# A change to a kernel

A Trainium2 kernel in raw Bass. Each change is traced through the code before it is run; then its result is given, and at the end why.

## The inputs

From the reference program:

~~~python
kernel_name = 'mk_seq_preln_d1_jaxref_r4_938cf9'
~~~

The reference program's inputs, by name, type and shape:

~~~text
L0_attn_hidden_states: float32 [8, 512, 512]
L0_attn_wq_a: float32 [384, 512]
L0_attn_q_norm_w: float32 [384]
L0_attn_wq_b: float32 [3072, 384]
L0_attn_wkv_a: float32 [192, 512]
L0_attn_kv_norm_w: float32 [128]
L0_attn_wkv_b: float32 [4096, 128]
L0_attn_wo: float32 [512, 2048]
L0_ffn_gate_w: float32 [512, 1536]
L0_ffn_up_w: float32 [512, 1536]
L0_ffn_down_w: float32 [1536, 512]
L0_ffn_gate_scale: float32 [1536]
L0_ffn_up_scale: float32 [1536]
L0_ffn_down_scale: float32 [512]
~~~

## The kernel

This version passes the check below. Parts that the changes do not touch are left out, as marked.

~~~python
from contextlib import ExitStack
import concourse.bass as bass
import numpy as np
from concourse import mybir
F32 = mybir.dt.float32
F16 = mybir.dt.float16
F8 = mybir.dt.float8e4
I32 = mybir.dt.int32
U16 = mybir.dt.uint16
ALU = mybir.AluOpType
ACT = mybir.ActivationFunctionType
AX_X = mybir.AxisListType.X
P = 128
B, S, H = 8, 512, 512
NH = 16
# ... lines 16 to 19 left out
NT = S // P
# ... lines 21 to 23 left out
HR = DR // 2
# ... lines 25 to 29 left out
KS = 2.0**6
SQ = 2.0**6
VS = 2.0**8
# ... lines 33 to 50 left out
def ffn_made(c):
# ... lines 52 to 57 stand in the diff
RSQRT_MAGIC = 0x5F3759DF
RSQRT_OPS = 9
RMS_N = RSQRT_OPS
def build(nc, x, w_a, w_pe, w_nope, w_k, w_v, w_o, norm_cols, kv_norm_row, w_ffn,
          gate_scale, up_scale, down_scale, ident_d, cos_d, sin_d, out):
    ctx = ExitStack()
    with ctx:
        def sb(name, shape, dt):
            return ctx.enter_context(nc.sbuf_tensor(name, shape, dt))
        def sem(name):
            return ctx.enter_context(nc.semaphore(name))
# ... lines 69 to 71 left out
        WVO = sb("WVO", [P, NH, 2, H], F16)
# ... lines 73 to 92 left out
        esum = sb("esum", [P, 2, NT], F32)
        dsum = sb("dsum", [P, NT], F32)
        rden = sb("rden", [P, NT], F32)
# ... lines 96 to 98 left out
        def carve(at, dt, *shape):
            size = {F32: 4, F16: 2, F8: 1, U16: 2}[dt]
            n = int(np.prod(shape))
            assert at % 4 == 0 and n * size % 4 == 0 and at + n * size <= ARENA_B, (at, shape)
            v = arena[:, at // 4:(at + n * size) // 4]
            if dt is not F32:
                v = v.bitcast(dt)
            if len(shape) == 1:
                return v
            names = "abcde"[:len(shape)]
            return v.rearrange(f"p ({' '.join(names)}) -> p {' '.join(names)}",
                               **{c: s for c, s in zip(names, shape)})
# ... lines 111 to 126 left out
        o_misc = take(6656)
# ... lines 128 to 132 left out
        KN, KPE = KRAW[:, :, 0:KL], KRAW[:, :, KL:KL + DR]
# ... lines 134 to 159 left out
        XR = carve(o_xr, F32, NT, H)
        XN = carve(o_xn, F32, NT, H)
        XT1 = carve(o_xn, F16, 2, NT, NK, P)
# ... lines 163 to 168 stand in the diff
        g_o = WVO.rearrange("p h a n -> p (h a n)").bitcast(F32).rearrange("p (h n) -> p h n", h=NH)
# ... lines 170 to 182 left out
        bank = [ctx.enter_context(nc.psum_tensor(f"bank{i}", [P, 512], F32)) for i in range(4, 8)]
        SC = ctx.enter_context(nc.psum_tensor("scores", [P, 4, 512], F32))
        BQ, BC, BO, BT = bank
        OBANK = (BO, BT, BC, BO)
        OBANK_END = (BO, BT, BC, BQ)
        VBANK_END = ((BQ[:, :], BC[:, :]), (SC[:, 0], SC[:, 1]))
        RBANK = (BO[:, :], BT[:, :])
        SETUP_KBANK = (BQ, BT, BC, BO)
# ... lines 191 to 196 stand in the diff
            "ld_id", "ld_const", "ld_ncol", "ld_a", "ld_pe", "ld_k", "ld_v", "ld_x", "ld_res", "ld_dsc",
            "stored", "turn", "c_cols", "k_scaled", "ab_psum", "vo_psum", "w_hi", "w_lo", "ab_cp", "ab_hi", "ab_lo",
# ... lines 199 to 202 left out
            "qpp", "rot4", "rot", "qpeh", "qpel",
# ... lines 204 to 214 stand in the diff
        class Chain:
            def __init__(self, eng, name, base):
                self.eng, self.sem, self.base, self.n = eng, s[name], base, 0
            def add(self, ins):
                self.n += 1
                ins.then_inc(self.sem, 1)
            def wait(self):
                self.eng.wait_ge(self.sem, self.base + self.n)
# ... lines 223 to 225 left out
        def tile(t):
            return slice(t * P, (t + 1) * P)
# ... lines 228 to 248 left out
        N_A, N_PE, N_AB, N_AB_FIRST = NK, NQ, NH // 4 * NQ, NQ
        N_W = N_A + N_PE + N_AB_FIRST
# ... lines 251 to 260 left out
        def _(sp):
# ... lines 262 to 286 left out
                sp.sem_inc(s["turn"])
# ... lines 288 to 291 left out
                sp.sem_inc(s["turn"])
# ... lines 293 to 297 left out
                sp.sem_inc(s["turn"])
# ... lines 299 to 324 left out
            def turn_input(b, p, stg):
                sp.wait_ge(s["xs"], (b + 1) * 2 * NT)
                for half in range(2):
                    two = slice(2 * half, 2 * half + 2)
                    sp.sem_inc(s["turn"])
                    sp.dma_start_transpose(XT1[:, p, two].rearrange("p t k q -> p (t k) q"),
                                           stg[:, p, two, :].rearrange("p t h -> p (t h)")).then_inc(s["xt1"], 16)
            def query_rows(a, half):
                two = slice(2 * half, 2 * half + 2)
                for p, made in enumerate(("qsh", "qsl")):
                    sp.wait_ge(s[made], a * NT + 2 * half + 2)
                    sp.sem_inc(s["turn"])
                    sp.dma_start_transpose(QT[:, p, two].rearrange("p t k q -> p (t k) q"),
                                           query_halves(a)[:, p, two, :].rearrange("p t n -> p (t n)")).then_inc(qt_t[half], 16)
            def key_rows(a):
                sp.wait_ge(s["kvh"], a + 1)
                sp.wait_ge(s["kvl"], a + 1)
                sp.sem_inc(s["turn"])
                sp.dma_start_transpose(KT.rearrange("p a (t q) -> p (a t) q", t=NT),
                                       KV.rearrange("p a t k -> p (a t k)")).then_inc(s["kt_t"], 16)
                sp.wait_ge(s["kph"], a * 2 + 2)
# ... lines 346 to 352 stand in the diff
                    if i == 6:
                        sp.wait_ge(s["qpel"], (b + 1) * N_ROT)
# ... lines 355 to 360 stand in the diff
                    if i == (2 if first else 1) and not last:
                        next_input(b)
                    if i in (11, 12) and not last:
# ... lines 364 to 369 stand in the diff
                    sp.wait_ge(s["qkv"], 2 * 2 * NT)
                    for c in range(NC_HEADS, NC_HEADS + 4):
                        weight_chunk(c)
                if not last:
# ... lines 374 to 383 left out
                    sp.wait_ge(s["qpel"], (b + 1) * N_ROT + NT)
# ... lines 385 to 392 left out
                if last:
                    sp.wait_ge(s["stored"], B * 16 * NT)
# ... lines 395 to 403 left out
            sp.dma_start(XR, x[0].rearrange("(t p) d -> p t d", p=P)).then_inc(s["ld_res"], 16)
# ... lines 405 to 408 left out
            rope_rows(1, 1)
# ... lines 410 to 417 stand in the diff
        def _(pe):
# ... lines 419 to 515 left out
            def absorb(h, g):
                if not (isinstance(g, int) and g == 0):
                    pe.wait_ge(s["qal"], g)
                if isinstance(h, int):
                    w = lambda p, j: WAB[:, p, h, tile(j)]
                else:
                    w = lambda p, j: WAB[:, p, :, :].rearrange("p h n -> p (h n)")[:, bass.ds(h * QL + j * P, P)]
                for j in range(NQ):
                    m = mul3(pe, BQ[:, :], lambda p: w(p, j), lambda p: QT[:, p, :, j, :], j == 0, j == NQ - 1)
                m.then_inc(s["qap"], 1)
            def scores(b, pair, par):
                g = b * NH + pair * 2 + par
                pe.wait_ge(s["qal"], g + 1)
                pe.wait_ge(q1_t[par], (b * (NH // 2) + pair + 1) * 16)
# ... lines 530 to 538 left out
                for t in range(NT):
                    dst = SC[:, t, :]
                    pe.matmul(dst, lhsT=Q1[:, par, tile(t)], rhs=KA[:, :], start=False, stop=False)
# ... lines 542 to 548 stand in the diff
                for j in range(NT):
                    pe.matmul(dst[:, :], lhsT=KV[:, 0, j, :], rhs=PT[:, par, 0, :, j, :], start=(j == 0), stop=False)
                    pe.matmul(dst[:, :], lhsT=KV[:, 1, j, :], rhs=PT[:, par, 0, :, j, :], start=False, stop=False)
                    m = pe.matmul(dst[:, :], lhsT=KV[:, 0, j, :], rhs=PT[:, par, 1, :, j, :], start=False,
                                  stop=(j == NT - 1))
                m.then_inc(s["ctp"], 1)
            def values_by_halves(b, par, dsts, ready=(), halves=range(2)):
                for half in halves:
                    pe.wait_ge(p_t[par][half], (b + 1) * (NH // 2) * 32)
                    if half < len(ready):
                        pe.wait_ge(*ready[half])
                    cols, two = slice(2 * half * P, 2 * half * P + 2 * P), slice(2 * half, 2 * half + 2)
                    for j in range(NT):
                        for m, (p, q) in enumerate(((0, 0), (1, 0), (0, 1))):
                            r = pe.matmul(dsts[half][:, cols], lhsT=KV[:, p, j, :], rhs=PT[:, par, q, two, j, :],
                                          start=(j == 0 and m == 0), stop=(j == NT - 1 and m == 2))
                    r.then_inc(s["ctp"], 1)
# ... lines 566 to 568 left out
            def end_project_out(b, k, half):
                h = NH - 2 + k
                for t in (2 * half, 2 * half + 1):
                    if t % 2 == 0:
                        n = b * N_CT + NH - 2 + 2 * k + t // 2 + 1
                        pe.wait_ge(s["cth"], n)
                        pe.wait_ge(s["ctl"], n)
                    pe.wait_ge(s["outr"], (b * NH + NH - 2) * NT + (t + 1 if k else 0))
                    mul3(pe, OBANK_END[t][:, :], lambda p: CT[:, p, tile(t)], lambda p: WVO[:, h, p, :], True,
                         True).then_inc(s["outp"], 1)
            def end_of_attention(b):
# ... lines 580 to 589 stand in the diff
                end_project_out(b, 0, 1)
# ... lines 591 to 593 left out
            def project_out(b, pair, par):
# ... lines 595 to 599 left out
                final = isinstance(h, int) and h == NH - 1
                n = b * N_CT + h + 1
                for t in range(NT):
                    if t == 0:
                        pe.wait_ge(s["cth"], n)
                        pe.wait_ge(s["ctl"], n)
                    if t == 2 and final:
                        pe.wait_ge(s["cth"], n + 1)
                        pe.wait_ge(s["ctl"], n + 1)
# ... lines 609 to 614 stand in the diff
                if weights:
                    output_weights(pair * 2 + par)
                scores(b, pair, par)
                if not first:
                    values(b, *before(pair, par))
                if weights and (pair * 2 + par + 2) % 4 == 0:
                    pe.wait_ge(s["ab_lo"], (pair * 2 + par + 2) // 4 * NQ)
                if ahead:
                    absorb(pair * 2 + par + 2, b * NH + pair * 2 + par + 2)
                if not first:
                    project_out(b, *before(pair, par))
            def attention(b, last, first):
                base = b * NH
                if first:
                    pe.wait_ge(s["w_lo"], SETUP_N)
# ... lines 630 to 633 left out
                scores(b, 0, 0)
# ... lines 635 to 642 stand in the diff
                    with pe.Fori(1, NH // 2 - 1) as pair:
                        head_step(b, pair, 0)
# ... lines 645 to 648 left out
                final = NH // 2 - 1
# ... lines 650 to 654 left out
                values(b, final - 1, 1)
                lat = (b + 1) * (2 * NT)
# ... lines 657 to 668 stand in the diff
                pe.wait_ge(s["ph"], ph + 2)
# ... lines 670 to 678 left out
                pe.wait_ge(s["outr"], ph + 2)
# ... lines 680 to 776 left out
            def batch(b, last, first=False):
                attention(b, last, first)
                ffn(b, last, first)
# ... lines 780 to 790 left out
        def _(act):
# ... lines 792 to 829 left out
            def x_hi(u, tiles=range(NT)):
# ... lines 831 to 893 left out
            def qa_hi(g, par):
                act.wait_ge(s["qap"], g + 1)
                act.activation(QA[:, par, 0, :], BQ[:, :], ACT.Copy, scale=QDOWN).then_inc(s["qah"], 1)
            def probs(g, par, first):
                for t in range(NT):
                    act.wait_ge(s["shift"], NT * g + t + 1)
                    if not first and t % 2 == 0:
                        act.wait_ge(s["pl"], 2 * g - 1 + t // 2)
                    act.activation(P32[:, t, :], SC[:, t, :], ACT.Exp, scale=EXP_SCALE, bias=shift[:, t:t + 1],
                                   accum_out=esum[:, par, t:t + 1]).then_inc(s["ex"], 1)
                    act.activation(PH[:, par, t, :], SC[:, t, :], ACT.Exp, scale=EXP_SCALE,
                                   bias=shift[:, t:t + 1]).then_inc(s["ph"], 1)
            def head_step(i, base, par, chunk=None, weights=False):
                g = base + i
                if weights:
                    output_hi(i)
                probs(g, par, False)
                if chunk is not None:
# ... lines 912 to 921 stand in the diff
                if first:
                    rot_hi(b, N_ROT_FFN + 1)
                    probs(base + 1, 1, False)
                    rot_hi(b, N_ROT_FFN + 2)
                else:
# ... lines 927 to 948 stand in the diff
                        round_rest(chunk_of(i))
                    if not last:
                        latent(b + 1, k)
# ... lines 952 to 957 stand in the diff
                for i in range(2, 2 * NT - 2):
# ... lines 959 to 963 left out
            def ffn(b, last, first):
# ... lines 965 to 968 left out
                def fused_hi(c):
# ... lines 970 to 972 left out
                    act.activation(FU[:, c % 4, 0, :], FT[:, c % 2, :], ACT.Copy).then_inc(s["fh"], 1)
# ... lines 974 to 979 left out
                for c in range(NF):
# ... lines 981 to 995 left out
                    if chunk is not None:
                        round_rest(chunk)
# ... lines 998 to 1005 stand in the diff
                act.activation(WA[:, 0, k, :], g_a[:, k, :], ACT.Copy, scale=WS).then_inc(s["w_hi"], 1)
            x_hi(0)
# ... lines 1008 to 1023 left out
            act.wait_ge(s["c_cols"], 4)
# ... lines 1025 to 1032 stand in the diff
        def _(dve):
            def split_lo(dst, src, scale, hi):
                return dve.scalar_tensor_tensor(out=dst, in0=src, scalar=scale, in1=hi, op0=ALU.mult, op1=ALU.subtract)
            def weights_lo(n, src, dst, scale):
                dve.wait_ge(s["w_hi"], n + 1)
                split_lo(dst(1), src, scale, dst(0)).then_inc(s["w_lo"], 1)
# ... lines 1039 to 1100 left out
            def x_lo(u, tiles=range(NT)):
# ... lines 1102 to 1106 left out
            def next_norm(b, part):
# ... lines 1108 to 1148 left out
            def rot_products(a, n, src):
# ... lines 1150 to 1153 left out
                pair = src.rearrange("p (h d two) -> p h d two", d=HR, two=2)
# ... lines 1155 to 1159 left out
            def rot_lo(a, n):
                half, t = n // NT, n % NT
                heads = slice(half * 8, half * 8 + 8)
                dve.wait_ge(s["qpeh"], a * N_ROT + n + 1)
                hi, lo = (slice(DR * o, DR * o + DR) for o in (t % 2, 1 - t % 2))
                dve.tensor_tensor(QPE[:, heads, t, lo], rot_buf(a, n).rearrange("p (h d) -> p h d", h=NH // 2),
                                  QPE[:, heads, t, hi], ALU.subtract).then_inc(s["qpel"], 1)
# ... lines 1167 to 1198 left out
            def qa_lo(g, par):
                dve.wait_ge(s["qah"], g + 1)
                split_lo(QA[:, par, 1, :], BQ[:, :], QDOWN, QA[:, par, 0, :]).then_inc(s["qal"], 1)
            def maxima(g):
                for t in range(NT):
                    dve.wait_ge(s["sp"], NT * g + t + 1)
                    dve.tensor_reduce(mx[:, t:t + 1], SC[:, t, :], AX_X, ALU.max).then_inc(s["mxr"], 1)
                    dve.wait_ge(s["mxr"], NT * g + t + 1)
                    dve.tensor_scalar(shift[:, t:t + 1], mx[:, t:t + 1], -EXP_SCALE, LN_BOOST, ALU.mult,
                                      ALU.add).then_inc(s["shift"], 1)
# ... lines 1209 to 1215 stand in the diff
                dve.tensor_scalar(CT[:, 0, cols], src[:, cols], CS, None, ALU.mult).then_inc(s["cth"], 1)
                dve.wait_ge(s["cth"], n + 1)
                split_lo(CT[:, 1, cols], src[:, cols], CS, CT[:, 0, cols]).then_inc(s["ctl"], 1)
            def add_out(g, t, banks=OBANK, by=rden):
                if t == 0:
                    dve.wait_ge(s["rden"], g + 1)
# ... lines 1222 to 1227 stand in the diff
                    round_chunk(chunk)
                maxima(g)
# ... lines 1230 to 1232 left out
                if part in (0, 1, 2):
                    next_norm(b, part)
                context(n - 1, slice(0, S))
# ... lines 1236 to 1242 stand in the diff
                    qa_lo(g + 2, par)
                if part in (2, 3):
# ... lines 1245 to 1248 left out
            def attention(b, last, first):
                base = b * NH
# ... lines 1251 to 1256 left out
                rot_products(b, N_ROT_FFN + 2, RBANK[N_ROT_FFN % 2])
# ... lines 1258 to 1270 stand in the diff
                g, u, n = b * NH + NH - 1, b + 1, b * N_CT + NH - 1
# ... lines 1272 to 1275 left out
                def stats(t):
                    dve.wait_ge(s["outr"], g * NT + t + 1)
                    ch.add(dve.bn_stats(bn[:, t, :], XR[:, t, :]))
                def norm(half):
# ... lines 1280 to 1285 left out
                    if half == 0:
# ... lines 1287 to 1297 stand in the diff
                for t in range(2):
# ... lines 1299 to 1317 left out
            def last_of_attention(b, first):
                g, u, n = b * NH + NH - 1, b + 1, b * N_CT + NH - 1
# ... lines 1320 to 1339 stand in the diff
                if first:
# ... lines 1341 to 1344 left out
                for t in range(NT):
                    add_out(g, t)
                    dve.wait_ge(s["outr"], g * NT + t + 1)
# ... lines 1348 to 1409 left out
            def batch(b, last, first=False):
                attention(b, last, first)
                if last:
                    end_of_attention(b)
                else:
                    last_of_attention(b, first)
                ffn(b, last, first)
# ... lines 1417 to 1436 left out
        def _(pool):
# ... lines 1438 to 1445 left out
            def keys_rotate(a):
                pool.wait_ge(s["lat"], (a + 1) * 2 * NT)
                kc = Chain(pool, "k_chain", a * 6)
                pair = KPE.rearrange("p t (d two) -> p t d two", two=2)
# ... lines 1450 to 1475 left out
            def absorbed_rest(m):
# ... lines 1477 to 1479 left out
                pool.tensor_tensor(dst(1), by_head(WST[:, m % 4, :]), dst(0), ALU.subtract).then_inc(s["ab_lo"], 1)
            def next_norm(b, t, stg):
                n = b * 2 * NT + 2 * t
                if t == 0:
                    pool.wait_ge(s["ln1_chain"], (b + 1) * (9 + RSQRT_OPS))
                    pool.sem_inc(s["turn"])
                pool.tensor_scalar(XN[:, t, :], XN[:, t, :], mv[:, t, 0:1], rs_x[:, t:t + 1], ALU.subtract,
                                   ALU.mult).then_inc(s["x32"], 1)
                pool.wait_ge(s["x32"], b * NT + t + 1)
                pool.sem_inc(s["turn"])
# ... lines 1490 to 1496 stand in the diff
                rotate(b, N_ROT_FFN)
                start = 7
# ... lines 1499 to 1504 stand in the diff
                    if first and 1 <= i < NC_HEADS - 1:
# ... lines 1506 to 1510 left out
            def ffn(b, last, first):
                if not last:
                    keys_rotate(b + 1)
                for c in range(NF):
# ... lines 1515 to 1520 left out
                    pool.tensor_tensor(FU[:, c % 4, 1, :], FT[:, c % 2, :], FU[:, c % 4, 0, :],
                                       ALU.subtract).then_inc(s["fl"], 1)
                    if 0 <= n < N_ROT_FFN and not last:
                        rotate(b + 1, n)
# ... lines 1525 to 1532 stand in the diff
# ... lines 1533 to 1541 left out
            rotate(0, 3)
# ... lines 1543 to 1550 stand in the diff
    inv = 1.0 / 10000.0 ** (np.arange(0, DR, 2, dtype=np.float32) / DR)
# ... lines 1552 to 1565 left out
        args.append(nc.dram_tensor(name, a.shape, mybir.dt.from_np(a.dtype), kind="ExternalInput").ap())
# ... lines 1567 to 1591 left out
~~~

## The check

Each version is built for the chip and then run in the instruction-level simulator with its race detector on. The run must end, and the outputs must be finite and agree with the reference within bounds. A version can fail by a data race, a semaphore race, a deadlock, NaN or inf, wrong values, a read of memory that it has not written, or a refusal by the build. The simulator fills memory that was never written with NaN and refuses most reads of bytes that still belong to an earlier tile.

## Change 1, to the kernel above

~~~diff
--- before.py
+++ after.py
@@ -52,6 +52,16 @@
     return ffn_chunk(c - 1) if c >= 1 else NC_HEADS - 1
 LATENTS = [("q", 0), ("k", 0), ("k", 1), ("q", 1), ("q", 2), ("k", 2), ("q", 3), ("k", 3)]
 N_CT = NH + 1
+B_PLAIN = 2
+N_DUO = NH // 2 - 1
+HB = H // 2
+N_BLK = 7
+W_B11, W_B21, W_T1, W_T2, W_T3, W_T4, W_B22 = range(N_BLK)
+N_EARLY = 4
+X_E1, X_O1, X_O2, X_S3, X_S1, X_S2, X_S4 = range(N_BLK)
+EARLY = [(X_E1, W_B11, 0, True), (X_S1, W_T1, 1, True), (X_O1, W_B21, 2, True), (X_S2, W_T2, 0, False)]
+LATE = [(X_S3, W_T3, 0, False), (X_S4, W_B22, 1, False), (X_O2, W_T4, 2, True)]
+ADDS = [(0, 0, 0), (1, 1, 1), (2, 0, 0), (0, 0, 1), (0, 1, 0), (0, 1, 1), (1, 0, 1), (2, 1, 0)]
 CHUNK_ROT = 5
 N_ROT = 2 * NT
 N_ROT_FFN = 5
@@ -163,6 +173,18 @@
         STG = carve(o_xt, F16, 2, NT, H)
         STG_FIRST = WFF[:, 3 * NK * FF - 2 * NT * H:].rearrange("p (a t h) -> p a t h", a=2, t=NT)
         assert at[0] <= ARENA_B, at[0]
+        duo = WVO.rearrange("p h a n -> p (h a n)")
+        n_blk = N_BLK * HB
+        WB = duo[:, 0:2 * n_blk].rearrange("p (a m n) -> p a m n", a=2, m=N_BLK)
+        X32 = duo[:, 2 * n_blk:4 * n_blk].bitcast(F32).rearrange("p (m n) -> p m n", m=N_BLK)
+        XP = [duo[:, (4 + 2 * q) * n_blk:(6 + 2 * q) * n_blk].rearrange("p (a m n) -> p a m n", a=2, m=N_BLK)
+              for q in range(2)]
+        assert 8 * n_blk == 2 * N_DUO * 2 * H
+        T32 = carve(o_misc, F32, 4, HB)
+        ROW = carve(o_misc, F32, 2, S)
+        rden_duo = sb("rden_duo", [P, 2, NT], F32)
+        w_duo = nc.dram_tensor("w_duo", (N_DUO, P, 2, N_BLK, HB), F16, kind="Internal").ap()
+        rows_d = nc.dram_tensor("rden_rows", (2, S), F32, kind="Internal").ap()
         wff32 = WFF[:, :].bitcast(F32)
         g_a = wff32[:, 0:NK * NA].rearrange("p (k n) -> p k n", k=NK)
         g_pe = carve(o_pt, F32, NQ, NH * DR)
@@ -191,6 +213,7 @@
         KBANK = (SC[:, 0], SC[:, 1], SC[:, 3], BO)
         QBANK = (BQ, BQ, SC[:, 2], BT)
         VBANK_LAST = (BQ, BC)
+        DBANK = (BO, BT, BC)
         def any_bank(n):
             return SC[:, n, :] if n < 4 else bank[n - 4][:, :]
         s = {n: sem(n) for n in (
@@ -204,11 +227,13 @@
             "lat", "qap", "qah", "qal", "mxr", "shift",
             "sp", "ex", "ph", "pl", "den", "rden", "ctp", "cth", "ctl", "outp", "outr",
             "gu", "th", "gt", "ft", "fh", "fl", "dn", "yt", "yo", "yv",
+            "t_plain", "t_sum", "t_hi", "t_lo", "t_out", "row_out", "x_hi", "x_sum", "x_lo", "w_early", "w_late",
         )}
         f_ld = [sem(f"f_ld{i}") for i in range(2)]
         qt_t = [sem(f"qt_t{half}") for half in range(2)]
         q1_t = [sem(f"q1_t{i}") for i in range(2)]
         p_t = [[sem(f"p_t{i}{h}") for h in range(2)] for i in range(2)]
+        row_in = [sem(f"row_in{par}") for par in range(2)]
         ld_x0 = [sem(f"ld_x0{t}") for t in range(NT)]
         ld_nope = [sem(f"ld_nope{q}") for q in range(4)]
         ld_o = [sem(f"ld_o{q}") for q in range(4)]
@@ -346,7 +371,33 @@
                 sp.wait_ge(s["kpl"], a + 1)
                 sp.sem_inc(s["turn"])
                 sp.dma_start_transpose(KAB.rearrange("p a (t q) -> p (a t) q", t=NT), KPE2).then_inc(s["kt_t"], 16)
-            def batch(b, last, first=False):
+            def plain_blocks(j):
+                if j == 0:
+                    sp.wait_ge(s["w_lo"], N_W + NH)
+                for h, n, m in ((0, 0, W_B11), (1, 0, W_B21), (1, 1, W_B22)):
+                    sp.dma_start(w_duo[j, :, :, m], WVO[:, 2 * j + h, :, n * HB:(n + 1) * HB]).then_inc(s["t_plain"], 16)
+            def sums_of_blocks(j):
+                sp.wait_ge(s["t_lo"], j + 1)
+                sp.dma_start(w_duo[j, :, :, W_T1:W_T1 + 4], WVO[:, 2 * j:2 * j + 2].rearrange(
+                    "p h a (m n) -> p h (a m) n", m=2)).then_inc(s["t_out"], 16)
+            def early_blocks(b, j):
+                if j == 0:
+                    sp.wait_ge(s["t_out"], 16 * N_DUO)
+                    sp.wait_ge(s["outp"], b * (NH * NT))
+                else:
+                    sp.wait_ge(s["outp"], b * (NH * NT) + 8 * (j - 1) + N_EARLY)
+                sp.dma_start(WB[:, :, 0:N_EARLY], w_duo[j, :, :, 0:N_EARLY]).then_inc(s["w_early"], 16)
+            def late_blocks(b, j):
+                if j > 0:
+                    sp.wait_ge(s["outp"], b * (NH * NT) + 8 * j)
+                sp.dma_start(WB[:, :, N_EARLY:], w_duo[j, :, :, N_EARLY:]).then_inc(s["w_late"], 16)
+            def row_of_head(b, i):
+                sp.wait_ge(s["rden"], b * NH + i + 1)
+                sp.dma_start(rows_d[i % 2].rearrange("(t p) -> p t", p=P), rden_duo[:, i % 2],
+                             allow_slow_non_contiguous=True).then_inc(s["row_out"], 16)
+                sp.wait_ge(s["row_out"], (b - B_PLAIN) * (16 * 2 * N_DUO) + 16 * (i + 1))
+                sp.dma_start(ROW[:, i % 2], rows_d[i % 2:i % 2 + 1].broadcast_to((P, S))).then_inc(row_in[i % 2], 16)
+            def batch(b, last, first=False, plain=False):
                 base = b * NH
                 stg = STG_FIRST if first else STG
                 for i in range(NH):
@@ -355,6 +406,21 @@
                     if i == 1:
                         sp.wait_ge(s["rot"], (b + 1) * 2 * N_ROT)
                     head(i, base, i % 2, ahead=i < NH - 2, first=first)
+                    if not plain:
+                        if i < 2 * N_DUO:
+                            row_of_head(b, i)
+                        if i == 0:
+                            early_blocks(b, 0)
+                            late_blocks(b, 0)
+                        elif i >= 4 and i % 2 == 0:
+                            early_blocks(b, i // 2 - 1)
+                        elif i >= 5:
+                            late_blocks(b, i // 2 - 1)
+                    elif not first:
+                        if i < N_DUO:
+                            plain_blocks(i)
+                        if i >= 4 and i % 2 == 0:
+                            sums_of_blocks(i // 2 - 2)
                     if i == 0 and not first:
                         sp.wait_ge(s["stored"], b * (16 * NT))
                         sp.dma_start(XR, xb[bass.ds(b, 1)].rearrange("a p t d -> (a p) t d")).then_inc(s["ld_res"], 16)
@@ -364,6 +430,8 @@
                         turn_input(b, i - 11, stg)
                     if first and 1 <= i <= NC_HEADS - 2:
                         weight_chunk(chunk_of(i) + 2)
+                if plain and not first:
+                    sums_of_blocks(N_DUO - 1)
                 sp.wait_ge(s["ctp"], (b + 1) * N_CT)
                 sp.dma_start(DSC, down_scale.rearrange("(a d) -> a d", a=1).broadcast_to((P, H))).then_inc(s["ld_dsc"], 16)
                 if first:
@@ -410,8 +478,9 @@
             output_matrix(1)
             output_matrix(2)
             output_matrix(3)
-            batch(0, False, first=True)
-            with sp.Fori(1, B - 1) as b:
+            batch(0, False, first=True, plain=True)
+            batch(1, False, plain=True)
+            with sp.Fori(B_PLAIN, B - 1) as b:
                 batch(b, False)
             batch(B - 1, True)
         @block.tensor
@@ -542,7 +611,11 @@
                     mul3(pe, dst, lambda p: QA[:, par, p, tile(t)], lambda p: KT[:, p, :], False, True).then_inc(s["sp"], 1)
             def values(b, pair, par, dst=BC):
                 g, n = b * NH + pair * 2 + par, b * N_CT + pair * 2 + par
-                if not (isinstance(g, int) and g == 0 or dst is BQ):
+                if b >= B_PLAIN and dst is BC:
+                    h = pair * 2 + par
+                    pe.wait_ge(s["cth"], n)
+                    pe.wait_ge(s["outr"], b * (NH * NT) + (0 if h < 3 else 8 * ((h - 3) // 2) + (3 if h % 2 else 8)))
+                elif not (isinstance(g, int) and g == 0 or dst is BQ):
                     pe.wait_ge(s["outr"], g * NT)
                 for half in range(2):
                     pe.wait_ge(p_t[par][half], (b * (NH // 2) + pair + 1) * 32)
@@ -580,10 +653,12 @@
                 final = NH // 2 - 1
                 scores(b, final, 0)
                 values(b, final - 1, 1)
+                duo_late(b, N_DUO - 2)
                 scores(b, final, 1)
-                project_out(b, final - 1, 1)
+                duo_early(b, N_DUO - 1)
+                duo_late(b, N_DUO - 1)
                 ph = (b * NH + NH - 1) * NT
-                values_by_halves(b, 0, VBANK_END[0], ((s["qal"], b * NH + NH), (s["outr"], (b * NH + NH - 2) * NT - 1)))
+                values_by_halves(b, 0, VBANK_END[0], ((s["qal"], b * NH + NH), (s["outr"], (b * NH + NH - 2) * NT)))
                 last = ((s["ph"], ph + 1), (s["ph"], ph + 2))
                 end_project_out(b, 0, 0)
                 values_by_halves(b, 1, VBANK_END[1], last, (0,))
@@ -609,6 +684,44 @@
                     if t == 3:
                         pe.wait_ge(s["outr"], g * NT + 1)
                     mul3(pe, OBANK[t][:, :], lambda p: CT[:, p, tile(t)], w, True, True).then_inc(s["outp"], 1)
+            def duo_product(j, x, w, k, start):
+                for t in range(2):
+                    dst = DBANK[k][:, t * HB:(t + 1) * HB]
+                    for m, (p, q) in enumerate(((0, 0), (0, 1), (1, 0))):
+                        r = pe.matmul(dst, lhsT=XP[j % 2][:, p, x, tile(t)], rhs=WB[:, q, w, :],
+                                      start=(start and t == 0 and m == 0), stop=(m == 2), skip_group_check=True)
+                return r
+            def duo_early(b, j):
+                n, base = (b - B_PLAIN) * N_DUO + j + 1, b * (NH * NT) + 8 * j
+                pe.wait_ge(s["w_early"], 16 * n)
+                pe.wait_ge(s["ctl"], b * N_CT + 2 * j + 2)
+                pe.wait_ge(s["outr"], base)
+                for k, (x, w, bk, start) in enumerate(EARLY):
+                    if x == X_S1:
+                        pe.wait_ge(s["x_lo"], n)
+                    if x == X_O1:
+                        pe.wait_ge(s["cth"], b * N_CT + 2 * j + 3)
+                    if x == X_S2:
+                        pe.wait_ge(s["outr"], base + 1)
+                    duo_product(j, x, w, bk, start).then_inc(s["outp"], 1)
+            def duo_late(b, j):
+                n, base = (b - B_PLAIN) * N_DUO + j + 1, b * (NH * NT) + 8 * j
+                pe.wait_ge(s["w_late"], 16 * n)
+                pe.wait_ge(s["outr"], base + 4)
+                for k, (x, w, bk, start) in enumerate(LATE):
+                    if x == X_O2 and 2 * j + 4 < NH:
+                        pe.wait_ge(s["cth"], b * N_CT + 2 * j + 4)
+                    duo_product(j, x, w, bk, start).then_inc(s["outp"], 2 if x == X_S3 else 1)
+            def duo_step(b, i, ahead=True):
+                pair, par = i // 2, i % 2
+                scores(b, pair, par)
+                values(b, *before(pair, par))
+                if ahead:
+                    absorb(i + 2, b * NH + i + 2)
+                if i >= 3 and i % 2:
+                    duo_early(b, (i - 3) // 2)
+                elif i >= 4:
+                    duo_late(b, (i - 4) // 2)
             def before(pair, par):
                 return (pair, 0) if par else (pair - 1, 1)
             def head_step(b, pair, par, first=False, ahead=True, weights=False):
@@ -635,8 +748,14 @@
                 absorb(2, base + 2)
                 for n in range(N_ROT_FFN + 1, N_ROT):
                     rotated_ahead(b, n)
-                head_step(b, 0, 1)
-                if first:
+                if b >= B_PLAIN:
+                    for i in range(1, NH - 2):
+                        duo_step(b, i)
+                else:
+                    head_step(b, 0, 1)
+                if b >= B_PLAIN:
+                    pass
+                elif first:
                     for i in range(2, NH - 2):
                         head_step(b, i // 2, i % 2, weights=True)
                 else:
@@ -657,12 +776,19 @@
                 pe.wait_ge(s["xt1"], (b + 1) * 64)
                 pe.wait_ge(s["qal"], base + NH)
                 latent("q", 0)
+                if b >= B_PLAIN:
+                    duo_late(b, N_DUO - 2)
                 scores(b, final, 1)
                 if first:
                     pe.wait_ge(s["w_lo"], N_W + NH)
-                project_out(b, final - 1, 1)
+                if b >= B_PLAIN:
+                    duo_early(b, N_DUO - 1)
+                else:
+                    project_out(b, final - 1, 1)
                 pe.wait_ge(s["lat"], lat + 1)
                 values(b, final, 0, BQ)
+                if b >= B_PLAIN:
+                    duo_late(b, N_DUO - 1)
                 ph = (base + NH - 1) * NT
                 pe.wait_ge(s["ph"], ph + 1)
                 latent("k", 0)
@@ -912,10 +1038,29 @@
                     round_half(chunk)
                     round_rest(chunk)
                 qa_hi(g + 2, par)
-            def attention(b, last, first):
+            def sum_hi(j):
+                act.wait_ge(s["t_sum"], 10 * (j + 1))
+                act.wait_ge(s["outp"], (NH + 2 * j + 2) * NT)
+                act.wait_ge(s["t_plain"], 16 * 3 * (j + 1))
+                act.activation(WVO[:, 2 * j].rearrange("p a n -> p (a n)"), T32.rearrange("p m n -> p (m n)"),
+                               ACT.Copy).then_inc(s["t_hi"], 1)
+            def context_hi(b, i):
+                j = i // 2
+                act.wait_ge(s["cth"], b * N_CT + i + 1)
+                if i % 2 == 0:
+                    act.wait_ge(s["outp"], b * (NH * NT) + 8 * j - 8)
+                x = slice(X_E1, X_E1 + 1) if i % 2 == 0 else slice(X_O1, X_O2 + 1)
+                act.activation(XP[j % 2][:, 0, x], X32[:, x], ACT.Copy).then_inc(s["x_hi"], 1)
+            def duo_step(b, i):
+                probs(b * NH + i, i % 2, False)
+                context_hi(b, i - 1)
+                qa_hi(b * NH + i + 2, i % 2)
+            def attention(b, last, first, plain):
                 base = b * NH
                 if not first:
                     act.wait_ge(s["yo"], b * NT)
+                if not plain:
+                    act.wait_ge(s["t_out"], 16 * N_DUO)
                 probs(base, 0, True)
                 qa_hi(base + 2, 0)
                 rot_hi(b, N_ROT_FFN)
@@ -927,22 +1072,29 @@
                     probs(base + 1, 1, False)
                     for n in range(N_ROT_FFN + 1, N_ROT):
                         rot_hi(b, n)
+                    if not plain:
+                        context_hi(b, 0)
                 qa_hi(base + 3, 1)
                 if first:
                     round_half(0)
                     round_rest(0)
                     for i in range(2, NH - 2):
                         head_step(i, base, i % 2, chunk=chunk_of(i), weights=True)
+                elif plain:
+                    for i in range(2, NH - 2):
+                        head_step(i, base, i % 2)
+                        if i >= 3 and i % 2:
+                            sum_hi((i - 3) // 2)
                 else:
-                    with act.Fori(1, NH // 2 - 1) as pair:
-                        i = pair * 2
-                        head_step(i, base, 0)
-                        head_step(i + 1, base, 1)
+                    for i in range(2, NH - 2):
+                        duo_step(b, i)
                 for k in range(2):
                     i = NH - 2 + k
                     if first and k == 0:
                         output_hi(i)
                     probs(base + i, k, False)
+                    if not plain and k == 0:
+                        context_hi(b, i - 1)
                     if first and k == 0:
                         output_hi(NH - 1)
                         round_half(chunk_of(i))
@@ -952,6 +1104,8 @@
                 if first:
                     round_half(chunk_of(NH - 1))
                     round_rest(chunk_of(NH - 1))
+                elif plain:
+                    sum_hi(N_DUO - 1)
                 if last:
                     x_hi(b + 1)
                     return
@@ -998,8 +1152,8 @@
                 if not last:
                     qa_hi((b + 1) * NH, 0)
                     qa_hi((b + 1) * NH + 1, 1)
-            def batch(b, last, first=False):
-                attention(b, last, first)
+            def batch(b, last, first=False, plain=False):
+                attention(b, last, first, plain)
                 ffn(b, last, first)
             act.wait_ge(s["ld_a"], 16)
             for k in range(N_A):
@@ -1025,8 +1179,9 @@
             for j in range(1, N_PE):
                 rope_weights_hi(j)
             setup_queries_and_keys()
-            batch(0, False, first=True)
-            with act.Fori(1, B - 1) as b:
+            batch(0, False, first=True, plain=True)
+            batch(1, False, plain=True)
+            with act.Fori(B_PLAIN, B - 1) as b:
                 batch(b, False)
             batch(B - 1, True)
         @block.vector
@@ -1209,7 +1364,8 @@
             def sums_of_head(g, par, to=rden):
                 dve.wait_ge(s["ex"], NT * g + NT)
                 dve.tensor_scalar(dsum[:], esum[:, par, :], KS * VS * CS, None, ALU.mult).then_inc(s["den"], 1)
-                dve.wait_ge(s["den"], g + 1)
+                b, i = g // NH, g % NH
+                dve.wait_ge(s["den"], g + 1 - 2 * N_DUO * max(0, b - B_PLAIN + (1 if b >= B_PLAIN and i >= NH - 2 else 0)))
                 dve.reciprocal(to[:], dsum[:]).then_inc(s["rden"], 1)
             def context(n, cols, src=BC):
                 dve.wait_ge(s["ctp"], n + 1)
@@ -1222,6 +1378,54 @@
                 dve.wait_ge(s["outp"], g * NT + t + 1)
                 dve.scalar_tensor_tensor(out=XR[:, t, :], in0=banks[t][:, :], scalar=by[:, t:t + 1],
                                          in1=XR[:, t, :], op0=ALU.mult, op1=ALU.add).then_inc(s["outr"], 1)
+            def row_of_sums(b, i):
+                g, par = b * NH + i, i % 2
+                dve.wait_ge(s["ex"], NT * g + NT)
+                dve.reciprocal(rden_duo[:, par], esum[:, par, :]).then_inc(s["rden"], 1)
+            def context_by_row(b, i):
+                n, j, par, k = b * N_CT + i, i // 2, i % 2, (b - B_PLAIN) * N_DUO + i // 2
+                dve.wait_ge(s["ctp"], n + 1)
+                dve.wait_ge(row_in[par], 16 * (k + 1))
+                if par == 0 and k > 0:
+                    dve.wait_ge(s["x_lo"], k)
+                x = X32[:, X_O1:X_O2 + 1] if par else X32[:, X_E1:X_S3 + 1:X_S3 - X_E1]
+                dve.tensor_tensor(x, BC[:, :].rearrange("p (m n) -> p m n", m=2),
+                                  ROW[:, par].rearrange("p (m n) -> p m n", m=2), ALU.mult).then_inc(s["cth"], 1)
+            def context_lo(b, i):
+                j, par = i // 2, i % 2
+                dve.wait_ge(s["x_hi"], (b - B_PLAIN) * 2 * N_DUO + i + 1)
+                x = slice(X_O1, X_O2 + 1) if par else slice(X_E1, X_E1 + 1)
+                dve.tensor_tensor(XP[j % 2][:, 1, x], X32[:, x], XP[j % 2][:, 0, x], ALU.subtract).then_inc(s["ctl"], 1)
+            def add_block(b, j, k):
+                base = b * (NH * NT) + 8 * j
+                if j == 0 and k == 0:
+                    dve.wait_ge(s["ld_res"], b * 16 + 16)
+                dve.wait_ge(s["outp"], base + k + 1)
+                if k in (2, 7):
+                    dve.wait_ge(s["outr"], base + (1 if k == 2 else 5))
+                bk, i, n = ADDS[k]
+                to = XR[:, 2 * i:2 * i + 2, n * HB:(n + 1) * HB]
+                dve.scalar_tensor_tensor(out=to, in0=DBANK[bk][:, :].rearrange("p (t n) -> p t n", t=2),
+                                         scalar=1.0 / (KS * VS), in1=to, op0=ALU.mult, op1=ALU.add).then_inc(s["outr"], 1)
+            def duo_adds(b, i):
+                if i >= 3 and i % 2:
+                    for k in range(N_EARLY):
+                        add_block(b, (i - 3) // 2, k)
+                elif i >= 4:
+                    for k in range(N_EARLY, 8):
+                        add_block(b, (i - 4) // 2, k)
+            def duo_step(b, i, part=None):
+                g = b * NH + i
+                maxima(g)
+                if part in (0, 1, 2):
+                    next_norm(b, part)
+                context_by_row(b, i - 1)
+                row_of_sums(b, i)
+                qa_lo(g + 2, i % 2)
+                context_lo(b, i - 1)
+                if part in (2, 3):
+                    next_norm(b, part + 1)
+                duo_adds(b, i)
             def head_step(i, b, par, ahead=True, chunk=None, part=None, weights=False, rot=None):
                 g, n = b * NH + i, b * N_CT + i
                 if chunk is not None:
@@ -1236,7 +1440,7 @@
                 if rot is not None:
                     rot_lo(b, rot)
                 if i == 1:
-                    dve.wait_ge(s["ld_res"], b * NH + 16)
+                    dve.wait_ge(s["ld_res"], b * 16 + 16)
                 for t in range(NT):
                     add_out(g - 1, t)
                 if ahead:
@@ -1258,13 +1462,23 @@
                 rot_lo(b, N_ROT_FFN)
                 if first:
                     head_step(1, b, 1, chunk=chunk_of(1), rot=N_ROT_FFN + 1)
+                elif b < B_PLAIN:
+                    head_step(1, b, 1)
+                    for n in range(N_ROT_FFN + 1, N_ROT):
+                        rot_lo(b, n)
                 else:
-                    head_step(1, b, 1)
+                    if b == B_PLAIN:
+                        dve.wait_ge(s["t_out"], 16 * N_DUO)
+                    row_of_sums(b, 0)
+                    duo_step(b, 1)
                     for n in range(N_ROT_FFN + 1, N_ROT):
                         rot_lo(b, n)
                 start = 4 if first else 3
                 for i in range(2, NH - 2):
                     part = i - start if 0 <= i - start < 4 and not last else None
+                    if b >= B_PLAIN:
+                        duo_step(b, i, part)
+                        continue
                     head_step(i, b, i % 2, chunk=chunk_of(i) if first else None, part=part,
                               weights=first, rot=N_ROT_FFN + 2 if first and i == 2 else None)
             def end_of_attention(b):
@@ -1287,11 +1501,12 @@
                         dve.wait_ge(s["pl"], (b + 1) * 2 * NH)
                     layer_norm(XN2, XR, two)
                 maxima(g - 1)
-                sums_of_head(g - 2, 1)
-                context(n - 2, slice(0, S))
+                context_by_row(b, NH - 3)
+                context_lo(b, NH - 3)
+                duo_adds(b, NH - 2)
                 maxima(g)
-                for t in range(NT):
-                    add_out(g - 2, t)
+                duo_adds(b, NH - 1)
+                duo_adds(b, NH)
                 sums_of_head(g - 1, 0)
                 for half in range(2):
                     context(n - 1 + half, cols[half], VBANK_END[0][half])
@@ -1320,20 +1535,30 @@
                 if first:
                     round_chunk(chunk_of(NH - 2))
                 maxima(g - 1)
-                sums_of_head(g - 2, 1)
+                if b >= B_PLAIN:
+                    context_by_row(b, NH - 3)
+                    context_lo(b, NH - 3)
+                    duo_adds(b, NH - 2)
+                else:
+                    sums_of_head(g - 2, 1)
                 if first:
                     output_lo(NH - 2)
-                context(n - 2, slice(0, S))
+                if b < B_PLAIN:
+                    context(n - 2, slice(0, S))
                 if first:
                     output_lo(NH - 1)
                 maxima(g)
-                for t in range(NT):
+                if b >= B_PLAIN:
+                    duo_adds(b, NH - 1)
+                for t in range(NT if b < B_PLAIN else 0):
                     add_out(g - 2, t)
                 if first:
                     clip_chunk(chunk_of(NH - 2))
                     join_chunk(chunk_of(NH - 2))
                 sums_of_head(g - 1, 0)
                 context(n - 1, slice(0, S), BQ)
+                if b >= B_PLAIN:
+                    duo_adds(b, NH)
                 for t in range(NT):
                     add_out(g - 1, t)
                 sums_of_head(g, 1)
@@ -1490,7 +1715,52 @@
                 pool.tensor_copy(stg[:, 0, t, :], XN[:, t, :]).then_inc(s["xs"], 1)
                 pool.wait_ge(s["xs"], n + 1)
                 pool.tensor_tensor(stg[:, 1, t, :], XN[:, t, :], stg[:, 0, t, :], ALU.subtract).then_inc(s["xs"], 1)
-            def attention(b, last, first):
+            def block_sums(j):
+                k, e, o = 10 * j, WVO[:, 2 * j], WVO[:, 2 * j + 1]
+                half = lambda v, p, n: v[:, p, n * HB:(n + 1) * HB]
+                t1, t2, t3, t4 = (T32[:, m] for m in range(4))
+                def step(to, x, y, op, after):
+                    if after:
+                        pool.wait_ge(s["t_sum"], k + after)
+                    pool.tensor_tensor(to, x, y, op).then_inc(s["t_sum"], 1)
+                if j == 0:
+                    pool.wait_ge(s["w_lo"], N_W + NH)
+                else:
+                    pool.wait_ge(s["t_hi"], j)
+                    pool.wait_ge(s["t_lo"], j)
+                step(t1, half(e, 0, 1), half(e, 0, 0), ALU.subtract, 0)
+                step(t4, half(e, 1, 1), half(e, 1, 0), ALU.subtract, 0)
+                step(t1, t1, t4, ALU.add, 2)
+                step(t3, half(o, 0, 1), half(e, 0, 1), ALU.subtract, 0)
+                step(t4, half(o, 1, 1), half(e, 1, 1), ALU.subtract, 3)
+                step(t3, t3, t4, ALU.add, 5)
+                step(t2, half(o, 0, 1), t1, ALU.subtract, 3)
+                step(t2, t2, half(o, 1, 1), ALU.add, 7)
+                step(t4, half(o, 0, 0), t2, ALU.subtract, 8)
+                step(t4, t4, half(o, 1, 0), ALU.add, 9)
+            def block_sums_lo(j):
+                pool.wait_ge(s["t_hi"], j + 1)
+                flat = lambda h: WVO[:, 2 * j + h].rearrange("p a n -> p (a n)")
+                pool.tensor_tensor(flat(1), T32.rearrange("p m n -> p (m n)"), flat(0), ALU.subtract).then_inc(s["t_lo"], 1)
+            def context_sums(b, j):
+                k, n = (b - B_PLAIN) * (5 * N_DUO) + 5 * j, b * N_CT + 2 * j
+                def step(to, x, y, op, after):
+                    if after:
+                        pool.wait_ge(s["x_sum"], k + after)
+                    pool.tensor_tensor(to, x, y, op).then_inc(s["x_sum"], 1)
+                pool.wait_ge(s["cth"], n + 2)
+                pool.wait_ge(s["outp"], b * (NH * NT) + 8 * j - 8)
+                x = [X32[:, m] for m in range(N_BLK)]
+                step(x[X_S1], x[X_S3], x[X_O2], ALU.add, 0)
+                step(x[X_S3], x[X_E1], x[X_S3], ALU.subtract, 1)
+                step(x[X_S2], x[X_S1], x[X_E1], ALU.subtract, 0)
+                step(x[X_S4], x[X_O1], x[X_S2], ALU.subtract, 3)
+                pool.wait_ge(s["x_sum"], k + 4)
+                pool.tensor_copy(XP[j % 2][:, 0, X_S3:], X32[:, X_S3:]).then_inc(s["x_sum"], 1)
+                pool.wait_ge(s["x_sum"], k + 5)
+                pool.tensor_tensor(XP[j % 2][:, 1, X_S3:], X32[:, X_S3:], XP[j % 2][:, 0, X_S3:],
+                                   ALU.subtract).then_inc(s["x_lo"], 1)
+            def attention(b, last, first, plain):
                 base = b * NH
                 if first:
                     pool.wait_ge(s["ab_lo"], 7)
@@ -1499,6 +1769,13 @@
                 stg = STG_FIRST if first else STG
                 for i in range(NH):
                     head(base + i, i % 2)
+                    if not plain and i >= 2 and i % 2 == 0:
+                        context_sums(b, i // 2 - 1)
+                    if plain and not first and i >= 2:
+                        if i % 2 == 0:
+                            block_sums(i // 2 - 1)
+                        else:
+                            block_sums_lo(i // 2 - 1)
                     if i == 0:
                         for n in range(N_ROT_FFN + 1, N_ROT):
                             rotate(b, n)
@@ -1525,8 +1802,8 @@
                 for t in range(2 if last else NT):
                     pool.wait_ge(s["yt"], b * NT + t + 1)
                     pool.tensor_tensor(XR[:, t, :], XR[:, t, :], YT[:, t], ALU.add).then_inc(s["yo"], 1)
-            def batch(b, last, first=False):
-                attention(b, last, first)
+            def batch(b, last, first=False, plain=False):
+                attention(b, last, first, plain)
                 ffn(b, last, first)
             pool.wait_ge(s["ld_k"], 32)
             pool.tensor_tensor(g_k, g_k, g_kn.unsqueeze(1).broadcast_to((P, NH, KL)), ALU.mult).then_inc(s["k_scaled"], 1)
@@ -1543,8 +1820,9 @@
             for m in range(5, N_AB):
                 absorbed_rest(m)
             rotate(0, NT)
-            batch(0, False, first=True)
-            with pool.Fori(1, B - 1) as b:
+            batch(0, False, first=True, plain=True)
+            batch(1, False, plain=True)
+            with pool.Fori(B_PLAIN, B - 1) as b:
                 batch(b, False)
             batch(B - 1, True)
 def _tables():
~~~

### Trace

**Step 1. Hunks in order.**
- Constants: `B_PLAIN=2`, `N_DUO=7`, block indices, and the `EARLY`, `LATE`, `ADDS` tables.
- Buffers: WVO is aliased as WB, X32 and XP. T32 and ROW sit at `o_misc`. `rden_duo` and DRAM `w_duo`, `rows_d` are new. DBANK = (BO, BT, BC).
- Semaphores: `t_*`, `row_out`, `x_*`, `w_early`, `w_late`, `row_in[2]`.
- SP: block stores in batch 1, then block loads and row broadcasts from batch 2; the loop starts at 2.
- PE: new waits in `values`, new `duo_product`, `duo_early`, `duo_late`, `duo_step`, and both batch tails.
- ACT: `sum_hi`, `context_hi`, `duo_step`.
- DVE: `den` wait, row contexts, block adds, both tails.
- Pool: `block_sums`, `block_sums_lo`, `context_sums`.

**Step 2. Algebra.** T1=B12-B11, T3=B22-B12, T2=B22-T1, T4=B21-T2. S1=A21+A22, S3=A11-A21, S2=S1-A11, S4=A12-S2. Bank 0 holds P1, then P1+P6, then adds P7. Bank 1 holds P5, then P5+P3. Bank 2 holds P2, later P4. `ADDS` gives C11=P1+P2, C22=P5+U3, C12=U2+(P5+P3) and C21=U3+P4. The sums are right.

**Step 3. Batch value on each engine.** Can `b >= B_PLAIN` meet a loop register? SP, ACT and Pool use the Python flag `plain`. PE and DVE test `b` directly, and their batch calls (780-790, 1417-1436) are left out and unchanged. The printed lines do not show whether they unroll, so that stays open. For the counts below, `b` is an integer.

**Step 4. `outp` and `outr` totals.** Early adds 4 and late adds 2+1+1=4, so seven pairs give 56. Two plain heads give 8, total 64 = NH*NT. The adds also give 8 per pair. The totals agree.

**Step 5. `den`.** Batches 0 and 1 leave 32. At b=2, head 14, g=46: 47-14=33. g=47: 34. At b=3, g=62: 63-28=35. Each equals the increment just issued.

**Step 6. Preparation in batch 1.** SP `plain_blocks(0)` waits `w_lo >= N_W + NH`. Does this block batch 0? The branch is `elif not first`, so it runs only in batch 1, after batch 0 rounds the last head. ACT `sum_hi(0)` at i=3 waits `outp` 72, reached when PE projects head 1 during head 2. Pool `block_sums_lo(0)` at i=3 waits `t_hi` 1, and SP at i=4 waits `t_lo` 1. No cycle is seen there.

The wait `t_plain >= 16*3*(j+1)` needs care. SP issues three DMAs per j on one semaphore, at i=0..6, so at `sum_hi(0)` stores of j=2 and 3 may be in flight. The Trainium skill's page on DMA says that two DMAs in flight sharing one semaphore can fill the count before the earlier one has landed. Whether 48 can be met that way before `sum_hi(0)` overwrites `WVO[:, 0]` is not traced here. This stays a doubt; intervening transposes may narrow it.

**Step 7. Row and weight traffic.** `row_out` is waited before the next DMA. `row_in` is split by parity, and row i+2 needs `rden` issued after DVE passed row i. `w_early` for j+1 waits `outp` of pair j +4, so PE has passed the earlier wait. These are ordered. Other users of `o_misc` are left out.

**Step 8. BC, first and middle trips.** The writer `values(h)` waits `cth >= b*17+h` and an `outr` bound. In step i=3 PE runs `values(2)`, then `duo_early(0)`, whose X_O1 product goes to BC after `pe.wait_ge(s["cth"], b * N_CT + 2 * j + 3)` = 17b+3. DVE step 3 runs `context_by_row(b, 2)`, which makes the count 17b+3 with ctp from `values(2)` already issued. That closes. `values(3)` waits `outr` base+3, add k=2 from BC. Step 4's `duo_late(0)` waits 17b+4, given by context 3. `values(4)` waits base+8. At j=3 (i=9): `values(8)` precedes, the wait is 17b+9, and context 8 supplies it. The pattern depends on `values(2j+2)` coming before `duo_early(j)`.

**Step 9. BC, last trip.** Does j=6 keep that order? In the non-last tail PE issues `scores(14)`, `values(13)`, latent q0, `duo_late(5)`, `scores(15)`, `duo_early(b, N_DUO - 1)`, and only then `values(b, final, 0, BQ)` for head 14. `duo_early(6)` waits 17b+15 at its third product.

What is `cth` then? Every context adds one: plain head h leaves 17b+h+1, confirmed by `n = b * N_CT + h + 1` in `project_out` and `dve.wait_ge(s["cth"], n + 1)` in `context`. Seventeen per batch come from 15 heads plus two halves of head 15. After `context_by_row(b, 13)` at b=2 the value is 34+14=48. The wait asks for 49.

**Step 10. Who could bring 49?** Only `context(n - 1, slice(0, S), BQ)` in `last_of_attention`. It begins with `dve.wait_ge(s["ctp"], n + 1)`, and that `ctp` is incremented by `values(b, final, 0, BQ)`, behind the stuck wait in PE's program. ACT and Pool never increment `cth`.

DVE also stops sooner: after `maxima(g)` it calls `duo_adds(b, NH - 1)`, i=15, so `add_block(b, 6, 2)` waits `outp` base+3. PE has issued E1 and S1 only, so `outp` is base+2. PE waits for `cth` 49 and DVE for `outp` base+3.

Is there a guard? `duo_late` has `and 2 * j + 4 < NH`, false at j=6. `duo_early` has only `if x == X_O1:`, so 15 is awaited. PE's queue cannot pass a waiting matmul to reach `values`, since matmuls run in program order.

**Step 11. Last batch.** `end_of_attention` has the same shape: `duo_early(b, N_DUO - 1)` and `duo_late` come before `values_by_halves(b, 0, ...)`, so batch 7 would stop too, but batch 2 stops first.

**Step 12. Remaining places.** XP reuse: `context_hi` waits `outp` 8j-8 relative to the batch, which is pair j-2 finished, matching two parities. X32 even slots wait for `x_lo` k. PSUM `start` is set only at t=0, m=0 on `start=True` entries; the t=1 half finds cleared bits and overwrites, as the Trainium skill's PSUM page states. `duo_early` S2 waits `outr` base+1 before bank 0 is written again. These hold.

**Step 13. Weighing.** One fault and one doubt stand. The `t_plain` prefix wait in batch 1 is the doubt, which depends on how DMA completions are treated. The `cth` wait at j=6 in batch 2 cannot be met on any schedule. The certain one leads: the forecast is a hang in the tail of batch 2, with a race report on `t_plain` as the lesser alternative.

Verdict before the run: it deadlocks (chance of passing: 4 in 100).

### Result

The version deadlocked.

~~~text
DeadlockException: Deadlock detected!
simulate(): machine quiescent with 33 timeline(s) still parked — deadlock:
  core 0 I-1428: parked on SemWait { wait: SyncWait { sync_type: semaphore, id: 167, ant_name: Some("ctp"), wait_mode: sem_ge_reg, wait_value: None, wait_reg: Some("SP_tmp_1425") }, receive_overhead_ns: 0 }
  core 0 I-17330: parked on SemWait { wait: SyncWait { sync_type: semaphore, id: 140, ant_name: Some("qkv"), wait_mode: sem_ge_reg, wait_value: None, wait_reg: Some("Activation_tmp_17327") }, receive_overhead_ns: 4 }
  core 0 I-20480: parked on SemWait { wait: SyncWait { sync_type: semaphore, id: 170, ant_name: Some("outp"), wait_mode: sem_ge_imm, wait_value: Some(179), wait_reg: None }, receive_overhead_ns: 11 }
  core 0 I-25781: parked on SemWait { wait: SyncWait { sync_type: semaphore, id: 155, ant_name: Some("lat"), wait_mode: sem_ge_reg, wait_value: None, wait_reg: Some("Pool_tmp_25778") }, receive_overhead_ns: 35 }
  core 0 I-6076: parked on SemWait { wait: SyncWait { sync_type: semaphore, id: 168, ant_name: Some("cth"), wait_mode: sem_ge_imm, wait_value: Some(49), wait_reg: None }, receive_overhead_ns: 29 }
[cut]
~~~

## Trying a fix

Steps 9 and 10 found it: the `cth` park at 49 is PE in `duo_early(2, 6)`, the `outp` park at 179 is DVE in `add_block(2, 6, 2)`. Pair 6 needs no such wait: head 14 uses BQ. Step 6's `t_plain` prefix and a late add after `context` are mended too.

~~~diff
--- before.py
+++ after.py
@@ -375,4 +375,6 @@
                 if j == 0:
                     sp.wait_ge(s["w_lo"], N_W + NH)
+                else:
+                    sp.wait_ge(s["t_plain"], 16 * 3 * j)
                 for h, n, m in ((0, 0, W_B11), (1, 0, W_B21), (1, 1, W_B22)):
                     sp.dma_start(w_duo[j, :, :, m], WVO[:, 2 * j + h, :, n * HB:(n + 1) * HB]).then_inc(s["t_plain"], 16)
@@ -700,5 +702,5 @@
                     if x == X_S1:
                         pe.wait_ge(s["x_lo"], n)
-                    if x == X_O1:
+                    if x == X_O1 and j < N_DUO - 1:
                         pe.wait_ge(s["cth"], b * N_CT + 2 * j + 3)
                     if x == X_S2:
@@ -1557,7 +1559,7 @@
                     join_chunk(chunk_of(NH - 2))
                 sums_of_head(g - 1, 0)
-                context(n - 1, slice(0, S), BQ)
                 if b >= B_PLAIN:
                     duo_adds(b, NH)
+                context(n - 1, slice(0, S), BQ)
                 for t in range(NT):
                     add_out(g - 1, t)
~~~

At j=6 the `ctl` wait for 17b+14 already covers the last read of BC. The SP wait orders each group of `t_plain` stores after the counted ones. `duo_adds(b, NH)` before `context` frees BO, BT and BC before `cth` admits head 14's projection; PE reaches `duo_late` without that context, so no cycle follows. Left-out waits in the tail, users of `o_misc` and the numerical bound remain unproved, and a hidden second fault is the main risk. Chance of passing: 66 in 100.

The patched version passed the check.

The run confirms that the hang is gone; the patched version was not run on a chip. The second hunk cures it. No run tested the other two alone: the first orders the groups of `t_plain` stores, and the third, whose need rests partly on left-out lines of `project_out`, puts pair 6's late adds before head 14's context. BC's last read is pair 5's k=7 add, covered by `outr`, not `ctl`; in batch 7 head 14 also uses BC, there after a wait on `outr` for all of pair 6's adds.

## Why change 1 failed

The rule that decides the case comes from the code: a wait cannot be met when the only increment left to it depends on an instruction behind it. Before the change, `project_out(b, final - 1, 1)` stood at this place in the tail; it needs the context of head 13, whose `values` PE had already issued, so no wait reached forward to head 14. A chip would hang too, since nothing else raises `cth`.

The trace in hindsight. Steps 9 and 10 decided it, and their argument holds. Step 9's seventeen `cth` counts are those of a batch before the last; in batch 7 head 14 also comes in halves, which changes nothing for batch 2. The immediates in the message also settle step 3's doubt: `b` is an integer on PE and DVE in batch 2, where step 3 had rested on left-out batch calls. Step 6's `t_plain` race was a doubt that the failing run does not bear out: it got through batch 1 with no race reported, although on the printed lines the stores of j=1 were ordered neither after the wait nor after the increments of the stores of j=0. The patched version orders them. Step 12 did not examine `project_out` of head 14 reusing BO, BT and BC: its `cth` count rises before `duo_adds(b, NH)` reads those banks. The patched version moves those adds ahead of the context; whether left-out lines of `project_out` already guarded them is not printed.

To carry over. When a pipelined loop's helper is reused in a tail that issues producer and consumer in another order, recompute each semaphore wait at the tail's indices and check that no increment it needs depends on work behind the wait.
